# A change to a kernel

A Trainium2 kernel in Tile for eight cores. Each change is traced through the code before it is run; then its result is given, and at the end why.

## The inputs

From the reference program:

~~~python
kernel_name = 'mk_xattn_seq_d1_seqx_r4_6f484b'
~~~

The reference program's inputs, by name, type and shape, before any split over the cores:

~~~text
x: bfloat16 [16, 256, 256]
ctx_1024: bfloat16 [16, 256, 256]
L0_xattn_sa_wq: bfloat16 [256, 256]
L0_xattn_sa_bq: bfloat16 [256]
L0_xattn_sa_wk: bfloat16 [256, 256]
L0_xattn_sa_bk: bfloat16 [256]
L0_xattn_sa_wv: bfloat16 [256, 256]
L0_xattn_sa_bv: bfloat16 [256]
L0_xattn_sa_wo: bfloat16 [256, 256]
L0_xattn_sa_bo: bfloat16 [256]
L0_xattn_ca_wq: bfloat16 [256, 256]
L0_xattn_ca_bq: bfloat16 [256]
L0_xattn_ca_wk: bfloat16 [256, 256]
L0_xattn_ca_bk: bfloat16 [256]
L0_xattn_ca_wv: bfloat16 [256, 256]
L0_xattn_ca_bv: bfloat16 [256]
L0_xattn_ca_wo: bfloat16 [256, 256]
L0_xattn_ca_bo: bfloat16 [256]
L0_xattn_ln1_g: bfloat16 [256]
L0_xattn_ln1_b: bfloat16 [256]
L0_xattn_ln2_g: bfloat16 [256]
L0_xattn_ln2_b: bfloat16 [256]
L0_xattn_ln3_g: bfloat16 [256]
L0_xattn_ln3_b: bfloat16 [256]
L0_xattn_router_w: bfloat16 [256, 8]
L0_xattn_router_b: bfloat16 [8]
L0_xattn_e_w1: bfloat16 [8, 256, 1024]
L0_xattn_e_b1: bfloat16 [8, 1024]
L0_xattn_e_w2: bfloat16 [8, 1024, 256]
L0_xattn_e_b2: bfloat16 [8, 256]
~~~

## The kernel

This version passes the check below. Parts that the changes do not touch are left out, as marked.

~~~python
from concourse import bass, mybir
import concourse.tile as tile
from concourse.libnrt import PhysicalAddress, get_dma_mask_from_physical, logical_to_physical_core_id
from concourse.masks import make_identity
F32 = mybir.dt.float32
BF = mybir.dt.bfloat16
F16 = mybir.dt.float16
I32 = mybir.dt.int32
U32 = mybir.dt.uint32
ACT = mybir.ActivationFunctionType
ALU = mybir.AluOpType
AX = mybir.AxisListType
ET = mybir.EngineType
H, HD, D, FF, E = 16, 16, 256, 1024, 8
SHIFT = 20.0
REC_LO, REC_HI = 1e-30, 1e28
def input_shard_spec():
    c = ("core_a", "core_b", "hbm")
    return {"x": (c, None, None), "ctx_1024": (c, None, None)}
def kernel(tc, ins, outs):
    nc = tc.nc
    P = 128
    NT = 4
    T = NT * P
    NS = 2 * T
    out = outs[0]
    I = lambda n: ins["L0_xattn_" + n]
    import contextlib
    with contextlib.ExitStack() as st:
        cp = st.enter_context(tc.sbuf_pool(name="const", bufs=1))
        wk = st.enter_context(tc.sbuf_pool(name="work", bufs=2))
        aps = contextlib.ExitStack()
        pa = aps.enter_context(tc.psum_pool(name="psa", bufs=2))
        ident = cp.tile([P, P], BF, name="ident")
        make_identity(nc, ident[:])
        ones = cp.tile([P, P], BF, name="ones")
        nc.vector.memset(ones[:], 1.0)
        msk = cp.tile([P, 8], F32, name="msk")
# ... lines 39 to 43 left out
        mhalf = cp.tile([P, 2], F32, name="mhalf")
        nc.vector.memset(mhalf[:], -0.5)
        shiftc = cp.tile([P, 1], F32, name="shiftc")
        nc.vector.memset(shiftc[:], -SHIFT)
        e0 = cp.tile([P, P], BF, name="e0")
        nc.vector.memset(e0[:], 0.0)
        nc.vector.memset(e0[0:1, :], 1.0)
        def load_w(name, eng):
            t = cp.tile([P, 2, D], BF, name="w_" + name)
            eng.dma_start(out=t[:], in_=I(name).rearrange("(a p) f -> p a f", p=P))
            return t
        tload = cp.tile([1, 1], F32, name="tload")
        nc.scalar.activation(tload[:], shiftc[0:1, :], ACT.Exp)
        x_sb = cp.tile([P, NT, D], BF, name="in_x")
        c_sb = cp.tile([P, NT, D], BF, name="in_c")
        xv = ins["x"].rearrange("b (i p) d -> p b i d", p=P)
        cv = ins["ctx_1024"].rearrange("b (i p) d -> p b i d", p=P)
        W = {}
        bc = {}
        def load_bc(n, eng, width=D):
            t = cp.tile([P, width], BF, name="bc_" + n)
            eng.dma_start(out=t[:], in_=I(n)[:].partition_broadcast(P))
            bc[n] = t
        cols0 = cp.tile([6, P], BF, name="cols0")
        COLS_A = ("ca_bq", "ln1_g", "ln1_b", "ln2_g", "ln2_b")
        colsA = cp.tile([10, P], BF, name="colsA")
        colsB = cp.tile([64, P], BF, name="colsB")
        def load_col(t, j, n, eng):
            eng.dma_start(out=t[2 * j:2 * j + 2, :], in_=I(n).rearrange("(a p) -> a p", p=P))
        nc.sync.dma_start(out=x_sb[:, 0:2], in_=xv[:, 0])
        load_col(cols0, 1, "sa_bk", nc.scalar)
        W["sa_wk"] = load_w("sa_wk", nc.sync)
        load_col(cols0, 0, "sa_bq", nc.scalar)
        W["sa_wq"] = load_w("sa_wq", nc.sync)
        nc.scalar.dma_start(out=x_sb[:, 2:4], in_=xv[:, 1])
        W["sa_wv"] = load_w("sa_wv", nc.sync)
        load_bc("sa_bv", nc.sync)
        nc.sync.dma_start(out=c_sb[:, 0:2], in_=cv[:, 0])
        nc.sync.dma_start(out=c_sb[:, 2:4], in_=cv[:, 1])
        W["ca_wk"] = load_w("ca_wk", nc.sync)
        load_col(cols0, 2, "ca_bk", nc.sync)
        W["sa_wo"] = load_w("sa_wo", nc.sync)
        load_bc("sa_bo", nc.sync)
        rw = cp.tile([P, 2, E], BF, name="rw")
        b2 = cp.tile([E, D], BF, name="b2")
        W["ca_wq"], W["ca_wo"], W["ca_wv"] = (cp.tile([P, 2, D], BF, name="w_" + n) for n in ("ca_wq", "ca_wo", "ca_wv"))
        for n, w in (("ca_bv", D), ("ca_bo", D), ("ln3_g", D), ("ln3_b", D), ("router_b", E)):
            bc[n] = cp.tile([P, w], BF, name="bc_" + n)
        def load_rest():
            for j, n in enumerate(COLS_A):
                load_col(colsA, j, n, nc.sync)
            nc.sync.dma_start(out=W["ca_wq"][:], in_=I("ca_wq").rearrange("(a p) f -> p a f", p=P))
        def load_rest2():
            for n in ("ca_wv", "ca_wo"):
                nc.sync.dma_start(out=W[n][:], in_=I(n).rearrange("(a p) f -> p a f", p=P))
                if n == "ca_wv":
                    nc.sync.dma_start(out=bc["ca_bv"][:], in_=I("ca_bv")[:].partition_broadcast(P))
            for n in ("ca_bo", "router_b", "ln3_g", "ln3_b"):
                nc.sync.dma_start(out=bc[n][:], in_=I(n)[:].partition_broadcast(P))
            nc.sync.dma_start(out=rw[:], in_=I("router_w").rearrange("(a p) e -> p a e", p=P))
            nc.sync.dma_start(out=b2[:], in_=I("e_b2")[:, :])
            nc.sync.dma_start(out=colsB[:], in_=I("e_b1").rearrange("e (a p) -> (e a) p", p=P))
        w1 = [cp.tile([P, 2, FF], BF, name=f"w1_{e}") for e in range(E)]
        w2 = [cp.tile([P, 8, D], BF, name=f"w2_{e}") for e in range(E)]
        st.enter_context(tc.manual_schedule(engines={ET.PE, ET.Activation, ET.DVE, ET.Pool}))
        ident16 = cp.tile([P, P], F16, name="ident16")
        tri = cp.tile([P, P], BF, name="tri")
        iota_s = cp.tile([P, T], F16, name="iota_s")
        iota_e = cp.tile([P, E], F32, name="iota_e")
        sid = cp.tile([P, NS // P], F32, name="sid")
        def late_consts():
            nc.gpsimd.tensor_copy(ident16[:], ident[:])
            nc.gpsimd.affine_select(out=tri[:], in_=ones[:], compare_op=ALU.is_gt, fill=0.0,
                                    base=0, pattern=[[1, P]], channel_multiplier=-1)
            nc.gpsimd.iota(iota_s[:], pattern=[[1, T]], base=1, channel_multiplier=0,
                           allow_small_or_imprecise_dtypes=True)
            nc.gpsimd.iota(iota_e[:], pattern=[[1, E]], base=0, channel_multiplier=0,
                           allow_small_or_imprecise_dtypes=True)
            nc.gpsimd.iota(sid[:], pattern=[[P, NS // P]], base=1, channel_multiplier=1,
                           allow_small_or_imprecise_dtypes=True)
            nc.gpsimd.memset(Vc[:, :, :, HD:HD + 1], 1.0)
        cneg = cp.tile([P, 4, P], BF, name="cneg")
        nc.vector.memset(cneg[:], 0.0)
        nc.gpsimd.affine_select(out=cneg[:], in_=cneg[:], compare_op=ALU.is_ge, fill=-1.0e30, base=0,
                                pattern=[[0, 4], [1, P]], channel_multiplier=-1)
        colS = cp.tile([P, 6], F32, name="colS")
        colA = cp.tile([P, 10], F32, name="colA")
        colB = cp.tile([P, 64], F32, name="colB")
        CB = {n: 2 * j for j, n in enumerate(("sa_bq", "sa_bk", "ca_bk") + COLS_A)}
        def col(n, g):
            k = CB[n] + g
            return colS[:, k:k + 1] if k < 6 else colA[:, k - 6:k - 5]
        def cols_T(src, n, dst):
            ps = pa.tile([P, n], BF, name="pcol", tag="M")
            nc.tensor.transpose(ps[:], src, ident[:n, :n])
            nc.vector.tensor_copy(dst, ps[:])
        def pair_T(src, dst, b, act=False):
            ps = pa.tile([P, 2, 2, P], BF, name="tp", tag="M")
            for i in range(2):
                for a in range(2):
                    nc.tensor.transpose(ps[:, a, i, :], src[:, 2 * b + i, a * P:(a + 1) * P], ident[:])
            o = dst[:, :, b * 256:(b + 1) * 256]
            i = ps[:].rearrange("p a i t -> p a (i t)")
            if act:
                nc.scalar.copy(o, i)
            else:
                nc.vector.tensor_copy(o, i)
        def proj_T(wt, srcT, g, tsl, dst, bias, act=False):
            n = tsl.stop - tsl.start
            ps = pa.tile([P, 512], F32, name="pj", tag="M")
            for a in range(2):
                nc.tensor.matmul(ps[:, :n], lhsT=wt[:, a, g * P:(g + 1) * P], rhs=srcT[:, a, tsl],
                                 start=(a == 0), stop=(a == 1))
            if act:
                nc.scalar.activation(dst, ps[:, :n], ACT.Identity, bias=bias)
            else:
                nc.vector.tensor_scalar(out=dst, in0=ps[:, :n], scalar1=bias, scalar2=None, op0=ALU.add)
        def proj_V(wt, srcT, V, bv, b):
            ps = pa.tile([P, 2, D], F32, name="pv", tag="M")
            for i in range(2):
                for a in range(2):
                    nc.tensor.matmul(ps[:, i, :], lhsT=srcT[:, a, (2 * b + i) * P:(2 * b + i + 1) * P],
                                     rhs=wt[:, a, :], start=(a == 0), stop=(a == 1))
            nc.vector.tensor_tensor(out=V[:, 2 * b:2 * b + 2, :, 0:HD],
                                    in0=ps[:].rearrange("p i (h e) -> p i h e", h=H),
                                    in1=bv[:].rearrange("p (h e) -> p h e", h=H).unsqueeze(1).to_broadcast(
                                        [P, 2, H, HD]), op=ALU.add)
        att = contextlib.ExitStack()
        ap_ = att.enter_context(tc.sbuf_pool(name="attn", bufs=1))
        xT = ap_.tile([P, 2, T], BF, name="xT")
        cT = ap_.tile([P, 2, T], BF, name="cT")
        Qs = ap_.tile([P, 2, T], BF, name="Qs")
        Qc = ap_.tile([P, 2, T], BF, name="Qc")
        Kb = [ap_.tile([P, 2, T], BF, name=f"Kb{k}") for k in range(2)]
        Ks32 = ap_.tile([P, H, T // 2], F32, name="Ks")
        Ks = Ks32[:].bitcast(BF)
        Kc32 = ap_.tile([P, H, T // 2], F32, name="Kc")
        Kc = Kc32[:].bitcast(BF)
        Vs = ap_.tile([P, NT, H, HD + 1], BF, name="Vs")
        Vc = ap_.tile([P, NT, H, HD + 1], BF, name="Vc")
        x1T = ap_.tile([P, 2, T], BF, name="x1T")
        recs = cp.tile([P, 2 * NT, H], F32, name="recs")
        x2 = cp.tile([P, NT, D], BF, name="x2")
        x2T = cp.tile([P, 2, T], BF, name="x2T")
# ... lines 188 to 191 left out
        yst32 = [cp.tile([P, 2, T // 2], F32, name=f"yst{k}") for k in range(3)]
        yst = [t[:].bitcast(BF) for t in yst32]
        def mask_heads(b, heads, eng):
            c = slice(b * 256, b * 256 + 256)
            for h in heads:
                o, i, m = Ks[:, h, c], Kb[0][:, h // 8, c], msk[:, h % 8:h % 8 + 1]
                if eng is nc.vector:
                    eng.tensor_scalar(out=o, in0=i, scalar1=m, scalar2=None, op0=ALU.mult)
                else:
                    eng.tensor_tensor(out=o, in0=i, in1=m.to_broadcast([P, 256]), op=ALU.mult)
        def spread(K, kb, js, c):
            v = K.rearrange("p (g j) t -> p j g t", j=8)
            for j in js:
                r = slice(HD * j, HD * j + HD)
                nc.sync.dma_start(out=v[r, j, :, c], in_=kb[r, :, c])
        def load_experts():
            for e in range(E):
                nc.sync.dma_start(out=w1[e][:], in_=I("e_w1")[e].rearrange("(a p) f -> p a f", p=P))
                nc.sync.dma_start(out=w2[e][:], in_=I("e_w2")[e].rearrange("(a p) d -> p a d", p=P))
        ORDER = (1, 0, 3, 2)
        class Post:
            def __init__(self, i, O, wo, bo, res, g, bb, dstT, tail):
                self.__dict__.update(i=i, O=O, wo=wo, bo=bo, res=res, g=g, bb=bb, dstT=dstT, tail=tail,
                                     ps=None, mv=None)
                rec = recs[:, ORDER.index(i) + (0 if wo is W["sa_wo"] else NT), :]
                nc.vector.reciprocal(rec, O[:, :, HD])
                self.on = wk.tile([P, D], BF, name="on")
                nc.vector.tensor_tensor(out=self.on[:].rearrange("p (h e) -> p h e", h=H), in0=O[:, :, 0:HD],
                                        in1=rec.unsqueeze(2).to_broadcast([P, H, HD]), op=ALU.mult)
            def tr(self):
                self.oT = wk.tile([P, 2, P], BF, name="oT")
                ps = pa.tile([P, 2, P], BF, name="tp", tag="S" if self.tail else "M")
                for a in range(2):
                    nc.tensor.transpose(ps[:, a, :], self.on[:, a * P:(a + 1) * P], ident[:])
                nc.vector.tensor_copy(self.oT[:], ps[:])
            def pre(self):
                if self.ps is None:
                    self.ps = pa.tile([P, D], F32, name="pw", tag="O" if self.tail else "M")[:]
                nc.tensor.matmul(self.ps, lhsT=e0[:], rhs=bc[self.bo][:], start=True, stop=False)
                self.res(self.ps, self.i)
            def wo_(self):
# ... lines 233 to 236 left out
                if self.mv is None:
                    self.mv = wk.tile([P, 2], F32, name="mv", tag="mvt" if self.tail else "mv")
                    self.rstd = wk.tile([P, 1], F32, name="rstd", tag="rst" if self.tail else "rstd")
                stats = wk.tile([P, 6], F32, name="stats")
                if not self.tail:
                    r = wk.tile([P, D], F32, name="r", bufs=3)
# ... lines 243 to 249 left out
            def z_(self):
                self.z = wk.tile([P, D], BF, name="z")
                nc.vector.tensor_scalar(out=self.z[:], in0=self.ps, scalar1=self.mv[:, 0:1],
                                        scalar2=self.rstd[:], op0=ALU.subtract, op1=ALU.mult)
            def trz(self):
                if self.tail:
                    pss = [pa.tile([P, P], BF, name="tz", tag="S")[:] for a in range(2)]
                else:
                    t = pa.tile([P, 2, P], BF, name="tz", tag="M")
                    pss = [t[:, a, :] for a in range(2)]
                for a in range(2):
                    nc.tensor.transpose(pss[a], self.z[:, a * P:(a + 1) * P], ident[:])
                for a in range(2):
                    o = self.dstT[:, a, self.i * P:(self.i + 1) * P]
                    if self.tail and a == 0:
                        nc.scalar.activation(o, pss[a], ACT.Identity, bias=col(self.bb, a), scale=col(self.g, a))
                    else:
                        nc.vector.tensor_scalar(out=o, in0=pss[a], scalar1=col(self.g, a), scalar2=col(self.bb, a),
                                                op0=ALU.mult, op1=ALU.add)
        def res_sa(ps, i):
            nc.tensor.matmul(ps, lhsT=ident[:], rhs=x_sb[:, i, :], start=False, stop=False)
        def res_ca(ps, i):
            for a in range(2):
                nc.tensor.matmul(ps[:, a * P:(a + 1) * P], lhsT=x1T[:, a, i * P:(i + 1) * P], rhs=ident[:],
                                 start=False, stop=False)
        def q_ca(i):
            ps = pa.tile([P, 2, P], F32, name="pq", tag="M")
            for g in range(2):
                for a in range(2):
                    nc.tensor.matmul(ps[:, g, :], lhsT=W["ca_wq"][:, a, g * P:(g + 1) * P],
                                     rhs=x1T[:, a, i * P:(i + 1) * P], start=(a == 0), stop=(a == 1))
            for g in range(2):
                nc.vector.tensor_scalar(out=Qc[:, g, i * P:(i + 1) * P], in0=ps[:, g, :],
                                        scalar1=col("ca_bq", g), scalar2=None, op0=ALU.add)
        def warm(n):
            ps = pa.tile([P, 512], F32, name="warm", tag="S")
            for _ in range(n):
                nc.tensor.matmul(ps[:], lhsT=ident[:], rhs=w1[0][:, 0, 0:512], start=True, stop=True)
        lg = cp.tile([P, NT, E], F32, name="lg")
        mx = cp.tile([P, NT, 8], F32, name="mx")
        ix = cp.tile([P, NT, 8], U32, name="ix")
        def logits(i):
            plg = pa.tile([P, E], F32, name="plg", tag="M")
            for a in range(2):
                nc.tensor.matmul(plg[:], lhsT=x2T[:, a, i * P:(i + 1) * P], rhs=rw[:, a, :],
                                 start=(a == 0), stop=(a == 1))
            nc.vector.tensor_tensor(out=lg[:, i], in0=plg[:], in1=bc["router_b"][:], op=ALU.add)
            nc.vector.max(mx[:, i, :], lg[:, i, :])
            nc.vector.max_index(ix[:, i, :], mx[:, i, :], lg[:, i, :])
        def x2_rows(i, act=False):
            ps = pa.tile([P, 2, P], BF, name="tx", tag="M")
            for a in range(2):
                nc.tensor.transpose(ps[:, a, :], x2T[:, a, i * P:(i + 1) * P], ident[:])
            src = ps[:].rearrange("p a d -> p (a d)")
            if act:
                nc.scalar.copy(x2[:, i, :], src)
            else:
                nc.vector.tensor_copy(x2[:, i, :], src)
        PE_MASK = (1,)
        units = []
        for Q, K, V, causal in ((Qs, Ks, Vs, True), (Qc, Kc, Vc, False)):
            for i in ORDER:
                kts = (0,) if causal and i % 2 == 0 else (0, 1)
                nh = 8 // len(kts)
                for u in range(H // nh):
                    units.append((Q, K, V, causal, i, kts, range(u * nh, u * nh + nh)))
        NU = len(units)
        pt, Ot = {}, {}
        def scores(n):
            Q, K, V, causal, i, kts, heads = units[n]
            S = pa.tile([P, 1024], F32, name="S", tag="S")
            w = len(heads) * P
            by_pe = causal and i in PE_MASK
            if by_pe:
                for c in range((len(kts) - 1) * w, len(kts) * w, 512):
                    nc.tensor.matmul(S[:, c:c + 512], lhsT=ident[:], rhs=cneg[:].rearrange("p a q -> p (a q)"),
                                     start=True, stop=False, skip_group_check=True)
            for kt in kts:
                for j, h in enumerate(heads):
                    k0 = (i // 2) * 256 + kt * P
                    c = kt * w + j * P
                    nc.tensor.matmul(S[:, c:c + P], lhsT=K[:, h, k0:k0 + P],
                                     rhs=Q[:, h // 8, i * P:(i + 1) * P],
                                     start=not (by_pe and kt == kts[-1]), stop=True, skip_group_check=True)
            p = ap_.tile([P, len(kts), len(heads), P], BF, name="p", tag="p", bufs=6)
            pt[n] = p
            nc.scalar.activation(p[:].rearrange("p k h q -> p (k h q)"), S[:], ACT.Exp, bias=shiftc[:], scale=0.25)
        def causal_mask(n):
            Q, K, V, causal, i, kts, heads = units[n]
            if causal and i not in PE_MASK:
                pm = pt[n][:, len(kts) - 1]
                nc.gpsimd.affine_select(out=pm, in_=pm, compare_op=ALU.is_ge, fill=0.0, base=0,
                                        pattern=[[0, len(heads)], [1, P]], channel_multiplier=-1)
        def av(n):
            Q, K, V, causal, i, kts, heads = units[n]
            if heads[0] == 0:
                Ot[causal, i] = pa.tile([P, H * (HD + 1)], F32, name="o", tag="O")
            O = Ot[causal, i][:].rearrange("p (h e) -> p h e", h=H)
            p = pt.pop(n)
            for j, h in enumerate(heads):
                for kt in kts:
                    nc.tensor.matmul(O[:, h, :], lhsT=p[:, kt, j, :], rhs=V[:, 2 * (i // 2) + kt, h, :],
                                     start=(kt == 0), stop=(kt == kts[-1]))
            return O if heads[-1] == H - 1 else None
        def make_post(causal, i, O, tail=False):
            if causal:
                return Post(i, O, W["sa_wo"], "sa_bo", res_sa, "ln1_g", "ln1_b", x1T, tail)
            return Post(i, O, W["ca_wo"], "ca_bo", res_ca, "ln2_g", "ln2_b", x2T, tail)
        full = slice(0, T)
        b0, b1 = slice(0, 256), slice(256, 512)
        def pre_warm(n):
            t = pa.tile([P, P], F32, name="pw0", tag="S")
            for _ in range(n):
                nc.tensor.matmul(t[:], lhsT=ones[:], rhs=ones[:], start=True, stop=True)
        pre_warm(24)
        pair_T(x_sb, xT, 0)
        cols_T(cols0[0:4], 4, colS[:, 0:4])
        pre_warm(4)
        proj_T(W["sa_wk"], xT, 0, b0, Kb[0][:, 0, b0], col("sa_bk", 0), act=True)
        mask_heads(0, range(0, 4), nc.vector)
        proj_T(W["sa_wq"], xT, 0, b0, Qs[:, 0, b0], col("sa_bq", 0), act=True)
        proj_T(W["sa_wk"], xT, 1, b0, Kb[0][:, 1, b0], col("sa_bk", 1), act=True)
        scores(0)
        mask_heads(0, range(4, 8), nc.vector)
        proj_T(W["sa_wq"], xT, 1, b0, Qs[:, 1, b0], col("sa_bq", 1))
        pair_T(x_sb, xT, 1)
        mask_heads(0, range(8, 12), nc.vector)
        scores(1)
        proj_T(W["sa_wk"], xT, 0, b1, Kb[0][:, 0, b1], col("sa_bk", 0), act=True)
        proj_T(W["sa_wk"], xT, 1, b1, Kb[0][:, 1, b1], col("sa_bk", 1), act=True)
        spread(Ks, Kb[0], range(4, 8), b1)
        load_rest()
        todo = {n: [] for n in range(NU + 8)}
        early = {n: [] for n in range(NU + 8)}
        first = {n: [] for n in range(NU + 8)}
        def at(n, f, *args, **kw):
            todo[n].append(lambda: f(*args, **kw))
        ck = lambda g, b: (W["ca_wk"], cT, g, b, Kb[1][:, g, b], col("ca_bk", g))
        at(0, late_consts)
        at(0, mask_heads, 0, range(12, 16), nc.vector)
        at(0, proj_V, W["sa_wv"], xT, Vs, bc["sa_bv"], 0)
        at(1, mask_heads, 1, range(8, 12), nc.gpsimd)
        at(1, proj_T, W["sa_wq"], xT, 0, b1, Qs[:, 0, b1], col("sa_bq", 0))
        at(1, mask_heads, 1, range(0, 4), nc.vector)
        at(2, proj_T, W["sa_wq"], xT, 1, b1, Qs[:, 1, b1], col("sa_bq", 1))
        at(2, cols_T, cols0[:], 6, colS[:])
        at(3, pair_T, c_sb, cT, 0)
        at(4, proj_T, *ck(0, b0))
        at(5, proj_T, *ck(1, b0))
        at(5, spread, Kc, Kb[1], range(8), b0)
        at(5, load_rest2)
        at(6, cols_T, colsA[:], 10, colA[:])
        at(6, proj_V, W["sa_wv"], xT, Vs, bc["sa_bv"], 1)
        at(11, pair_T, c_sb, cT, 1)
        at(12, proj_T, *ck(0, b1))
        at(13, proj_T, *ck(1, b1))
        at(13, spread, Kc, Kb[1], range(8), b1)
        at(13, load_experts)
        at(12, proj_V, W["ca_wv"], cT, Vc, bc["ca_bv"], 0)
        at(16, proj_V, W["ca_wv"], cT, Vc, bc["ca_bv"], 1)
        for k in range(3):
            at(13 + k, nc.gpsimd.memset, yst32[k][:], 0.0)
        at(20, cols_T, colsB[:], 64, colB[:])
        def schedule_post(n, causal, i, O):
            post = make_post(causal, i, O)
            pl = lambda k, f, *a: first[n + k].append(lambda: f(*a))
            pl(1, post.tr)
            if causal and i == ORDER[0]:
                pl(2, post.wo_)
                pl(4, post.z_)
                pl(5, post.trz)
                early[n + 6].append(lambda: q_ca(i))
            elif causal and i == ORDER[1]:
                pl(3, post.wo_)
                pl(5, post.z_)
                pl(6, post.trz)
                early[n + 7].append(lambda: q_ca(i))
            elif causal:
                pl(2, post.wo_)
                pl(4, post.z_)
                pl(5, post.trz)
                pl(6, q_ca, i)
            else:
                k = 1 if i == ORDER[2] else 0
                pl(2, post.wo_)
                pl(4 - k, post.z_)
                pl(5 - k, post.trz)
                pl(6 - k, logits, i)
                pl(6 - k, x2_rows, i)
        def run_units():
            nxt = 0
            for n in range(NU):
                for f in early[n]:
                    f()
                if n + 2 < NU:
                    scores(n + 2)
                causal_mask(n)
                while nxt <= n - (2 if units[nxt][3] and units[nxt][4] not in PE_MASK else 1):
                    O = av(nxt)
                    if O is not None:
                        schedule_post(n, units[nxt][3], units[nxt][4], O)
                    nxt += 1
                for f in first[n] + todo[n]:
                    f()
        ixf = cp.tile([P, 2, NT], F32, name="ixf")
        M12 = cp.tile([P, 2, NT, E], BF, name="M12")
        C12 = cp.tile([P, 2, NT, E], BF, name="C12")
        M = cp.tile([P, NT, E], BF, name="M")
        C = cp.tile([P, NT, E], BF, name="C")
        ex = cp.tile([P, NT, 8], F32, name="ex")
        toti = cp.tile([1, 2, E], I32, name="toti")
        sme = cp.tile([P, NT], F32, name="sme")
        dp = cp.tile([P, NT], F32, name="dp")
        p1 = cp.tile([P, NT, E], F32, name="p1")
        tot = cp.tile([P, E], F32, name="tot")
        ie_b = iota_e[:].unsqueeze(1).unsqueeze(1).to_broadcast([P, 2, NT, E])
        ix_b = ixf[:].unsqueeze(3).to_broadcast([P, 2, NT, E])
        def routing():
            nc.vector.tensor_copy(ixf[:], ix[:, :, 0:2].rearrange("p i k -> p k i"))
            nc.vector.tensor_tensor(out=M12[:], in0=ie_b, in1=ix_b, op=ALU.is_equal)
            nc.vector.tensor_tensor(out=M[:], in0=M12[:, 0], in1=M12[:, 1], op=ALU.add)
            nc.gpsimd.tensor_tensor(out=ex[:], in0=mx[:], in1=mx[:, :, 0:1].to_broadcast([P, NT, 8]),
                                    op=ALU.subtract)
            nc.scalar.activation(ex[:], ex[:], ACT.Exp)
            ptot = pa.tile([P, 2, E], F32, name="ptot", tag="M")
            for i in range(NT):
                nc.tensor.matmul(ptot[:, 0, :], lhsT=ones[:], rhs=M[:, i], start=(i == 0), stop=(i == NT - 1))
            ppos = pa.tile([P, NT, E], F32, name="ppos", tag="M")
            for i in range(NT):
                for j in range(i + 1):
                    nc.tensor.matmul(ppos[:, i, :], lhsT=(tri if j == i else ones)[:], rhs=M[:, j, :],
                                     start=(j == 0), stop=(j == i))
            nc.vector.tensor_tensor(out=C12[:], in0=ie_b, in1=ix_b, op=ALU.is_gt)
            nc.vector.tensor_scalar(out=toti[:, 0, :], in0=ptot[0:1, 0, :], scalar1=1.0, scalar2=float(T),
                                    op0=ALU.max, op1=ALU.min)
            nc.vector.tensor_tensor(out=C[:], in0=C12[:, 0], in1=C12[:, 1], op=ALU.add)
            nc.vector.tensor_reduce(out=sme[:], in_=ex[:], axis=AX.X, op=ALU.add)
            nc.vector.tensor_tensor(out=dp[:], in0=ex[:, :, 1], in1=ex[:, :, 0], op=ALU.subtract)
            nc.vector.scalar_tensor_tensor(out=p1[:], in0=ppos[:], scalar=1.0, in1=M[:],
                                           op0=ALU.add, op1=ALU.mult)
            nc.vector.reciprocal(sme[:], sme[:])
            nc.vector.tensor_tensor(out=dp[:], in0=dp[:], in1=sme[:], op=ALU.mult)
            nc.scalar.activation(dp[:], dp[:], ACT.Exp)
            poff = pa.tile([P, E], F32, name="poff", tag="M")
            for i in range(NT):
                nc.tensor.matmul(poff[:], lhsT=ones[:], rhs=C[:, i], start=(i == 0), stop=(i == NT - 1))
            return poff
        def routing_end(poff):
            nc.vector.tensor_copy(tot[:], poff[:])
            nc.vector.tensor_scalar(out=toti[:, 1, :], in0=poff[0:1, :], scalar1=0.0, scalar2=float(NS),
                                    op0=ALU.max, op1=ALU.min)
            nc.vector.tensor_scalar(out=toti[:, 1, E - 1:E], in0=poff[0:1, E - 1:E], scalar1=float(NS - T),
                                    scalar2=float(NS), op0=ALU.max, op1=ALU.min)
        okt = cp.tile([P, 2 * NT * H], BF, name="okt")
        ok1 = cp.tile([P, 2 * NT * H], BF, name="ok1")
        bad = cp.tile([1, 1], I32, name="bad")
        low = cp.tile([1, 1], F32, name="low")
        def guard(lo, hi):
            r = recs[:, lo:hi, :].rearrange("p i h -> p (i h)")
            o = okt[:, lo * H:hi * H]
            nc.gpsimd.tensor_scalar(out=ok1[:, lo * H:hi * H], in0=r, scalar1=REC_LO, scalar2=None, op0=ALU.is_ge)
            nc.gpsimd.tensor_scalar(out=o, in0=r, scalar1=REC_HI, scalar2=None, op0=ALU.is_le)
            nc.gpsimd.tensor_tensor(out=o, in0=o, in1=ok1[:, lo * H:hi * H], op=ALU.mult)
        def guard_mm():
            pg = pa.tile([1, 2 * NT * H], F32, name="pg", tag="S")
            nc.tensor.matmul(pg[:], lhsT=ones[:, 0:1], rhs=okt[:], start=True, stop=True)
            return pg
        def guard_flag(pg):
            nc.vector.tensor_reduce(out=low[:], in_=pg[:], axis=AX.X, op=ALU.min)
            nc.vector.tensor_scalar(out=bad[:], in0=low[:], scalar1=P - 0.5, scalar2=None, op0=ALU.is_lt)
        def exact():
            cmask = ex_.tile([P, 3 * P], F32, name="cmask")
# ... lines 522 to 524 left out
            for Q, K, V, wo, bo, g_, b_, dstT, causal in (
                    (Qs, Ks, Vs, W["sa_wo"], "sa_bo", "ln1_g", "ln1_b", x1T, True),
                    (Qc, Kc, Vc, W["ca_wo"], "ca_bo", "ln2_g", "ln2_b", x2T, False)):
                with tc.For_i(0, NT, 1) as k:
                    i = (k + ORDER[-1] + 1) % NT
                    q0 = i * P
                    b = i // 2
                    qt = ex_.tile([P, 2, P], BF, name="qt")
                    nc.vector.tensor_copy(qt[:], Q[:, :, bass.ds(q0, P)])
                    on = ex_.tile([P, D], BF, name="on_x")
                    with tc.For_i(0, 8, 1) as j:
                        kj = ex_.tile([P, 2, 2 * P], BF, name="kj")
                        kv = K.rearrange("p (g r) t -> p g (r t)", g=2)
                        nc.vector.tensor_copy(kj[:], kv[:, :, bass.ds(j * T + b * (2 * P), 2 * P)])
                        vj = ex_.tile([P, 2, 2, HD + 1], BF, name="vj")
# ... lines 540 to 544 left out
                        S = pa.tile([P, 2, 2 * P], F32, name="Sx", tag="S")
                        for g in range(2):
                            nc.tensor.matmul(S[:, g, :], lhsT=qt[:, g, :], rhs=kj[:, g, :], start=True, stop=True)
                        sc = ex_.tile([P, 2, 2 * P], F32, name="sc")
                        nc.vector.tensor_scalar(out=sc[:], in0=S[:], scalar1=0.25, scalar2=None, op0=ALU.mult)
                        if causal:
                            for g in range(2):
                                nc.vector.tensor_tensor(out=sc[:, g], in0=sc[:, g],
                                                        in1=cmask[:, bass.ds(P - (i % 2) * P, 2 * P)], op=ALU.add)
                        top = ex_.tile([P, 2], F32, name="top")
# ... lines 555 to 557 left out
                        pb = ex_.tile([P, 2, 2 * P], BF, name="pb")
                        nc.scalar.activation(pb[:], sc[:], ACT.Exp)
                        pT_ = pa.tile([P, 2, 2, P], BF, name="pT", tag="M")
# ... lines 561 to 563 left out
                        pT = ex_.tile([P, 2, 2, P], BF, name="pTs")
                        nc.vector.tensor_copy(pT[:], pT_[:])
                        O = pa.tile([P, 2, HD + 1], F32, name="ox", tag="M")
# ... lines 567 to 570 left out
                        rec = ex_.tile([P, 2], F32, name="rec_x")
# ... lines 572 to 575 left out
                    oT = ex_.tile([P, 2, P], BF, name="oT_x")
                    tp = pa.tile([P, 2, P], BF, name="tp_x", tag="M")
# ... lines 578 to 580 left out
                    ps = pa.tile([P, D], F32, name="pw_x", tag="M")
                    nc.tensor.matmul(ps[:], lhsT=e0[:], rhs=bc[bo][:], start=True, stop=False)
                    if causal:
                        xr = ex_.tile([P, D], BF, name="xr")
                        nc.vector.tensor_copy(xr[:], x_sb[:].rearrange("p i d -> p (i d)")[:, bass.ds(i * D, D)])
                        nc.tensor.matmul(ps[:], lhsT=ident[:], rhs=xr[:], start=False, stop=False)
                    else:
                        x1 = ex_.tile([P, 2, P], BF, name="x1")
# ... lines 589 to 594 left out
                    stats = ex_.tile([P, 6], F32, name="stats_x")
                    mv = ex_.tile([P, 2], F32, name="mv_x")
                    rstd = ex_.tile([P, 1], F32, name="rstd_x")
                    nc.vector.bn_stats(stats[:], ps[:])
                    nc.vector.bn_aggr(mv[:], stats[:])
                    nc.vector.tensor_scalar(out=rstd[:], in0=mv[:, 1:2], scalar1=1e-5, scalar2=None, op0=ALU.add)
                    nc.gpsimd.tensor_tensor(out=rstd[:], in0=rstd[:], in1=mhalf[:, 0:1], op=ALU.pow)
                    z = ex_.tile([P, D], BF, name="z_x")
                    nc.vector.tensor_scalar(out=z[:], in0=ps[:], scalar1=mv[:, 0:1], scalar2=rstd[:],
                                            op0=ALU.subtract, op1=ALU.mult)
                    tz = pa.tile([P, 2, P], BF, name="tz_x", tag="M")
                    for a in range(2):
                        nc.tensor.transpose(tz[:, a, :], z[:, a * P:(a + 1) * P], ident[:])
                    y = ex_.tile([P, 2, P], BF, name="y_x")
                    for a in range(2):
                        nc.vector.tensor_scalar(out=y[:, a, :], in0=tz[:, a, :], scalar1=col(g_, a),
                                                scalar2=col(b_, a), op0=ALU.mult, op1=ALU.add)
                    nc.vector.tensor_copy(dstT[:, :, bass.ds(q0, P)], y[:])
                    if causal:
                        pq = pa.tile([P, 2, P], F32, name="pq_x", tag="M")
                        qn = ex_.tile([P, 2, P], BF, name="qn")
                        for g in range(2):
                            for a in range(2):
                                nc.tensor.matmul(pq[:, g, :], lhsT=W["ca_wq"][:, a, g * P:(g + 1) * P],
                                                 rhs=y[:, a, :], start=(a == 0), stop=(a == 1))
                            nc.vector.tensor_scalar(out=qn[:, g, :], in0=pq[:, g, :], scalar1=col("ca_bq", g),
                                                    scalar2=None, op0=ALU.add)
                        nc.vector.tensor_copy(Qc[:, :, bass.ds(q0, P)], qn[:])
                    else:
                        plg = pa.tile([P, E], F32, name="plg_x", tag="M")
                        for a in range(2):
                            nc.tensor.matmul(plg[:], lhsT=y[:, a, :], rhs=rw[:, a, :], start=(a == 0),
                                             stop=(a == 1))
                        lgx = ex_.tile([P, E], F32, name="lgx")
                        mxx = ex_.tile([P, 8], F32, name="mxx")
                        ixx = ex_.tile([P, 8], U32, name="ixx")
                        nc.vector.tensor_tensor(out=lgx[:], in0=plg[:], in1=bc["router_b"][:], op=ALU.add)
                        nc.vector.max(mxx[:], lgx[:])
                        nc.vector.max_index(ixx[:], mxx[:], lgx[:])
                        nc.vector.tensor_copy(mx[:].rearrange("p i k -> p (i k)")[:, bass.ds(i * 8, 8)], mxx[:])
                        nc.vector.tensor_copy(ix[:].rearrange("p i k -> p (i k)")[:, bass.ds(i * 8, 8)], ixx[:])
                        px = pa.tile([P, 2, P], BF, name="px_x", tag="M")
                        for a in range(2):
                            nc.tensor.transpose(px[:, a, :], y[:, a, :], ident[:])
                        nc.vector.tensor_copy(x2[:].rearrange("p i d -> p (i d)")[:, bass.ds(i * D, D)],
                                              px[:].rearrange("p a d -> p (a d)"))
            nc.vector.tensor_copy(last.on[:], on[:])
            last.tr()
            last.wo_()
        why = "flags, counts and offsets are clamped on the vector engine before the load"
        at(NU - 1, guard, 0, 2 * NT - 1)
        run_units()
        O = av(NU - 1)
        last = make_post(False, ORDER[-1], O, tail=True)
        guard(2 * NT - 1, 2 * NT)
        for f in first[NU] + todo[NU]:
            f()
        last.tr()
        pg = guard_mm()
        guard_flag(pg)
        last.wo_()
        for n in range(NU + 1, NU + 8):
            for f in first[n] + todo[n]:
                f()
        redo = nc.values_load(bad[0:1, 0:1], min_val=0, max_val=1, skip_runtime_bounds_check_because=why)
        with tc.sbuf_pool(name="exact", bufs=1) as ex_:
            with tc.If(redo != 0, preferred_fallthrough_block=False):
                exact()
        warm(2)
        last.z_()
        last.trz()
        logits(ORDER[-1])
        x2_rows(ORDER[-1], act=True)
        warm(2)
        poff = routing()
        routing_end(poff)
        warm(3)
        att.close()
        rt = st.enter_context(tc.sbuf_pool(name="route", bufs=1, reuse_waits="tile"))
        def regs(eng, row):
            _, vals = nc.values_load_multi_w_load_instructions(
                toti[0:1, row, :], engines=[eng], min_val=0 if row else 1, max_val=NS if row else T,
                skip_runtime_bounds_check_because=why)
            return vals
        cnt_pe = regs(ET.PE, 0)
        cnt_act = regs(ET.Activation, 0)
        cnt_dve = regs(ET.DVE, 0)
        shp = {}
        def shape_regs(e):
            r = nc.tensor.shape_register(e)
            nc.tensor.move_shape([r], [[(1, cnt_pe[e])]])
            a = nc.scalar.shape_register(e)
            nc.scalar.move_shape([a], [[(1, cnt_act[e])]])
            v = nc.vector.shape_register(e)
            nc.vector.move_shape([v], [[(1, cnt_dve[e])]])
            shp[e] = (r, a, v)
        NST = NS // P
        yT = rt.tile([P, 2, NS + T], BF, name="yT")
        sel, pd, xg, hT, py = {}, {}, {}, {}, {}
        def open_pp():
            aps.close()
            return st.enter_context(tc.psum_pool(name="psm", bufs=2, reuse_waits="tile"))
        def make_sel(e):
            v = shp[e][2]
            sel[e] = wk.tile([P, NT, T], BF, name="sel", tag="sel", bufs=2)
            for i in range(NT):
                nc.vector.tensor_scalar(out=sel[e][:, i, :].shape_from_register(v),
                                        in0=iota_s[:].shape_from_register(v),
                                        scalar1=p1[:, i, e:e + 1], scalar2=None, op0=ALU.is_equal)
        def disp_mm(e, a, i):
            r = shp[e][0]
            if i == 0:
                pd[e, a] = pp.tile([P, 512], F32, name=f"pd{a}", tag=f"D{a}", bufs=1)
            nc.tensor.matmul(pd[e, a][:].shape_from_register(r), lhsT=x2[:, i, a * P:(a + 1) * P],
                             rhs=sel[e][:, i, :].shape_from_register(r), start=(i == 0), stop=(i == NT - 1))
        def disp_cp(e, a):
            v = shp[e][2]
            xg[e, a] = wk.tile([P, T], BF, name=f"xg{a}", tag=f"xg{a}", bufs=2)
            nc.vector.tensor_copy(xg[e, a][:].shape_from_register(v), pd[e, a][:].shape_from_register(v))
        def l1(e, ft):
            r, a_, _ = shp[e]
            if ft == 0:
                hT[e] = wk.tile([P, 8, T], BF, name="hT", tag="hT", bufs=2)
            ps = pp.tile([P, 512], F32, name="ph", tag="M", bufs=4)
            for a in range(2):
                nc.tensor.matmul(ps[:, :].shape_from_register(r), lhsT=w1[e][:, a, ft * P:(ft + 1) * P],
                                 rhs=xg[e, a][:].shape_from_register(r), start=(a == 0), stop=(a == 1))
            nc.scalar.activation(hT[e][:, ft, :].shape_from_register(a_), ps[:, :].shape_from_register(a_),
                                 ACT.Gelu, bias=colB[:, e * 8 + ft:e * 8 + ft + 1])
        def l2(e, ft):
            r = shp[e][0]
            if ft == 0:
                py[e] = pp.tile([P, 2, 512], F32, name="py", tag="S", bufs=1)
            for a in range(2):
                nc.tensor.matmul(py[e][:, a, :].shape_from_register(r), lhsT=w2[e][:, ft, a * P:(a + 1) * P],
                                 rhs=hT[e][:, ft, :].shape_from_register(r), start=(ft == 0), stop=(ft == 7))
        def y_out(e):
            a_ = shp[e][1]
            for a in range(2):
                nc.scalar.activation(yst[e % 3][:, a, :].shape_from_register(a_),
                                     py[e][:, a, :].shape_from_register(a_), ACT.Copy)
        def y_place(e):
            nc.vector.tensor_copy(yT[:, :, bass.ds(off_last if e == E - 1 else off_dve[e], T)], yst[e % 3])
        Comb = rt.tile([P, NST, T], BF, name="Comb")
        def comb_parts(s, eng):
            c0 = rt.tile([P, 2, T], BF, name="c0", tag="c0" if eng is nc.vector else "c1", bufs=2)
            yield eng.tensor_scalar(out=c0[:], in0=srow[:], scalar1=sid[:, s:s + 1], scalar2=None, op0=ALU.is_equal)
            yield eng.tensor_tensor(out=c0[:], in0=c0[:], in1=wrow[:], op=ALU.mult)
            yield eng.tensor_tensor(out=Comb[:, s, :], in0=c0[:, 0], in1=c0[:, 1], op=ALU.add)
        def row(src, idn, dst, k):
            ps = pp.tile([P, 512], F32, name="prow", tag="M", bufs=4)
            for i in range(NT):
                nc.tensor.matmul(ps[:, i * P:(i + 1) * P], lhsT=src[:, k, i:i + 1].to_broadcast([P, P]),
                                 rhs=idn[:], start=True, stop=True)
            nc.vector.tensor_copy(dst[:, k, :], ps[:])
# ... lines 750 to 757 left out
        make_sel(1)
        off_dve = regs(ET.DVE, 1)
        off_last = nc.values_load(toti[0:1, 1, E - 1:E], engines=[ET.DVE], min_val=NS - T, max_val=NS,
                                  skip_runtime_bounds_check_because=why)
        for e in range(2, E):
            shape_regs(e)
        wts = rt.tile([P, 2, NT], F32, name="wts")
        wd2 = rt.tile([P, 2, NT, E], F32, name="wd2")
        wd = rt.tile([P, NT, E], BF, name="wd")
        sm = rt.tile([P, 2, NT, E], F32, name="sm")
        slot = rt.tile([P, 2, NT], F32, name="slot")
        wts16 = rt.tile([P, 2, NT], BF, name="wts16")
        slot16 = rt.tile([P, 2, NT], F16, name="slot16")
        srow = rt.tile([P, 2, T], F16, name="srow")
        wrow = rt.tile([P, 2, T], BF, name="wrow")
        wdT = rt.tile([E, NT, P], BF, name="wdT")
        p2 = rt.tile([P, NT, E], F32, name="p2")
        def prep():
            nc.vector.tensor_scalar(out=wts[:, 0], in0=dp[:], scalar1=1.0, scalar2=None, op0=ALU.add)
            nc.vector.reciprocal(wts[:, 0], wts[:, 0])
            nc.vector.tensor_tensor(out=wts[:, 1], in0=dp[:], in1=wts[:, 0], op=ALU.mult)
            nc.vector.tensor_copy(wts16[:], wts[:])
            nc.gpsimd.tensor_tensor(out=p2[:], in0=p1[:], in1=tot[:].unsqueeze(1).to_broadcast([P, NT, E]),
                                    op=ALU.add)
            nc.gpsimd.tensor_tensor(out=sm[:], in0=M12[:], in1=p2[:].unsqueeze(1).to_broadcast([P, 2, NT, E]),
                                    op=ALU.mult)
            nc.gpsimd.tensor_tensor(out=wd2[:], in0=M12[:], in1=wts[:].unsqueeze(3).to_broadcast([P, 2, NT, E]),
                                    op=ALU.mult)
            nc.gpsimd.tensor_tensor(out=wd[:], in0=wd2[:, 0], in1=wd2[:, 1], op=ALU.add)
        def prep2():
            nc.vector.tensor_reduce(out=slot[:], in_=sm[:], axis=AX.X, op=ALU.add)
            nc.vector.tensor_copy(slot16[:], slot[:])
        def prep_wd():
            pwt = pp.tile([E, NT, P], BF, name="pwt", tag="M", bufs=4)
            for i in range(NT):
                nc.tensor.transpose(pwt[:, i, :], wd[:, i, :], ident[:])
            nc.vector.tensor_copy(wdT[:], pwt[:])
        ysb = rt.tile([P, NST, D], BF, name="ysb")
        pc = {}
        def y_rows(s):
            ps = pp.tile([P, 2, P], BF, name="pyt", tag=f"D{s % 2}", bufs=1)
            for a in range(2):
                nc.tensor.transpose(ps[:, a, :], yT[:, a, s * P:(s + 1) * P], ident[:])
            psv = ps[:].rearrange("p a d -> p (a d)")
            if s % 2:
                nc.vector.tensor_copy(ysb[:, s, :], psv)
            else:
                nc.scalar.copy(ysb[:, s, :], psv)
        def combine_head(i):
            pc[i] = pp.tile([P, 512], F32, name="pc", tag="M", bufs=4)[:, :D]
            nc.tensor.matmul(pc[i], lhsT=ident[:], rhs=x2[:, i, :], start=True, stop=False)
            nc.tensor.matmul(pc[i], lhsT=wdT[:, i, :], rhs=b2[:], start=False, stop=False)
        def combine(i, tiles):
            for s in tiles:
                nc.tensor.matmul(pc[i], lhsT=Comb[:, s, i * P:(i + 1) * P], rhs=ysb[:, s, :],
                                 start=False, stop=(s == NST - 1))
# ... lines 814 to 818 left out
        for e in range(E + 1):
            for ft in range(8):
                if e + 1 < E and ft < 4:
                    for k in (2 * ft, 2 * ft + 1):
                        disp_mm(e + 1, k // 4, k % 4)
# ... lines 824 to 827 left out
                if e >= 1:
                    for g in L2_AT.get(ft, ()):
                        l2(e - 1, g)
                if e >= 2 and combs and ft == 3:
                    cur = comb_parts(combs.pop(0), nc.vector)
                    next(cur)
                if ft == 4 and e + 2 < E:
                    make_sel(e + 2)
                if ft in (5, 6) and e >= 2:
                    next(cur, None)
                if ft == 5 and e == 0:
                    prep()
                if ft == 7 and e == 0:
                    prep2()
                if e == 1 and ft in (1, 3):
                    row(slot16, ident16, srow, ft // 2)
                if e == 1 and ft in (5, 7):
                    row(wts16, ident, wrow, (ft - 5) // 2)
                if e >= 2 and ft in (1, 5):
                    next(pool_c, None)
                if ft == 6 and e == 2:
                    prep_wd()
                if e == E and ft < NT:
                    combine_head(ft)
                if e == E and ft >= 4:
                    y_rows(ft - 4)
            if e >= 1:
# ... lines 855 to 865 left out
        mine = [rt.tile([P, D], BF, name=f"mine{i}") for i in range(NT)]
        every = [rt.tile([P, 8, D], BF, name=f"every{i}") for i in range(NT)]
        ov = out.rearrange("(r b) (i p) d -> p r (b i) d", r=8, p=P)
        def send_tile(cc, k):
            for arm in tc.SwitchCoreId([ET.Pool, ET.SP]):
                rank = arm.logical % 8
                def phys(r):
                    return logical_to_physical_core_id(arm.logical - rank + r, arm.node_id_4, trn_type="TRN2")
                if rank == 0:
# ... lines 875 to 878 left out
                    nc.sync.dma_start(out=ov[:, 1:8, k, :], in_=every[k][:, 1:8, :])
                else:
                    to = phys(0)
                    pa = PhysicalAddress.from_phys(to, node_id=arm.node_id_4)
                    cc.remote_dma(every[k][:, rank, :], mine[k][:], remote_sem=cc.sems[k], pid=pa.pnc,
                                  routing_id=pa.rid, dma_engine_mask=get_dma_mask_from_physical(arm.pa.phys, to))
        with tc.collective(replica_groups=[list(range(8))], shared_outs=[t[:] for t in every], sems=NT) as cc:
            mv3, rs3, tmp3 = {}, {}, {}
            for i in range(NT + 1):
                k = i - 1
                if i < NT:
                    ps = pc[i]
                    combine(i, range(half, NST))
                    st3 = wk.tile([P, 6], F32, name="st3")
                    nc.vector.bn_stats(st3[:], ps)
                    mv3[i] = wk.tile([P, 2], F32, name="mv3")
                    rs3[i] = wk.tile([P, 1], F32, name="rs3")
                    tmp3[i] = rt.tile([P, D], F32, name="tmp3", bufs=2)
# ... lines 897 to 909 left out
~~~

## The check

Each version is built for the chip and then run in the instruction-level simulator with its race detector on. The run must end, and the outputs must be finite and agree with the reference within bounds. A version can fail by a data race, a semaphore race, a deadlock, NaN or inf, wrong values, a read of memory that it has not written, or a refusal by the build. The simulator fills memory that was never written with NaN and refuses most reads of bytes that still belong to an earlier tile. Tile gives a tile its slot at its first write; tiles of one tag take their slots in the order in which the code first writes them, while other ready work may be reordered; a deadlock over slots is found when the kernel is built.

## Change 1, to the kernel above

~~~diff
--- before.py
+++ after.py
@@ -105,7 +105,6 @@
             nc.sync.dma_start(out=colsB[:], in_=I("e_b1").rearrange("e (a p) -> (e a) p", p=P))
         w1 = [cp.tile([P, 2, FF], BF, name=f"w1_{e}") for e in range(E)]
         w2 = [cp.tile([P, 8, D], BF, name=f"w2_{e}") for e in range(E)]
-        st.enter_context(tc.manual_schedule(engines={ET.PE, ET.Activation, ET.DVE, ET.Pool}))
         ident16 = cp.tile([P, P], F16, name="ident16")
         tri = cp.tile([P, P], BF, name="tri")
         iota_s = cp.tile([P, T], F16, name="iota_s")
@@ -398,7 +397,7 @@
         at(5, proj_T, *ck(1, b0))
         at(5, spread, Kc, Kb[1], range(8), b0)
         at(5, load_rest2)
-        at(6, cols_T, colsA[:], 10, colA[:])
+        at(4, cols_T, colsA[:], 10, colA[:])
         at(6, proj_V, W["sa_wv"], xT, Vs, bc["sa_bv"], 1)
         at(11, pair_T, c_sb, cT, 1)
         at(12, proj_T, *ck(0, b1))
@@ -412,30 +411,16 @@
         at(20, cols_T, colsB[:], 64, colB[:])
         def schedule_post(n, causal, i, O):
             post = make_post(causal, i, O)
-            pl = lambda k, f, *a: first[n + k].append(lambda: f(*a))
-            pl(1, post.tr)
-            if causal and i == ORDER[0]:
-                pl(2, post.wo_)
-                pl(4, post.z_)
-                pl(5, post.trz)
-                early[n + 6].append(lambda: q_ca(i))
-            elif causal and i == ORDER[1]:
-                pl(3, post.wo_)
-                pl(5, post.z_)
-                pl(6, post.trz)
-                early[n + 7].append(lambda: q_ca(i))
-            elif causal:
-                pl(2, post.wo_)
-                pl(4, post.z_)
-                pl(5, post.trz)
-                pl(6, q_ca, i)
+            pl = lambda f, *a: first[n + 1].append(lambda: f(*a))
+            pl(post.tr)
+            pl(post.wo_)
+            pl(post.z_)
+            pl(post.trz)
+            if causal:
+                pl(q_ca, i)
             else:
-                k = 1 if i == ORDER[2] else 0
-                pl(2, post.wo_)
-                pl(4 - k, post.z_)
-                pl(5 - k, post.trz)
-                pl(6 - k, logits, i)
-                pl(6 - k, x2_rows, i)
+                pl(logits, i)
+                pl(x2_rows, i)
         def run_units():
             nxt = 0
             for n in range(NU):
@@ -660,6 +645,7 @@
         with tc.sbuf_pool(name="exact", bufs=1) as ex_:
             with tc.If(redo != 0, preferred_fallthrough_block=False):
                 exact()
+        st.enter_context(tc.manual_schedule(engines={ET.PE, ET.Activation, ET.DVE, ET.Pool}))
         warm(2)
         last.z_()
         last.trz()
~~~

### Trace

1. The diff, in order.
 - Hunk 1: `manual_schedule` for PE, Activation, DVE and Pool no longer opens before `ident16`.
 - Hunk 2: `cols_T(colsA → colA)` moves from slot 6 to slot 4. It uses PSUM tag M and buffers `colsA`, `colA`.
 - Hunk 3: `schedule_post` puts every part of a post into `first[n + 1]`, and `early` is no longer filled. It touches tags M, O, the `wk` tags, `x1T`, `Qc`, `x2T`, `lg`, `mx`, `ix`, `x2`.
 - Hunk 4: the same `manual_schedule` opens after the `exact` pool closes, before `warm(2)`.
 No shape, pool or `bufs` value changes.

2. Unit numbers. Causal: i=1 has `kts=(0,1)`, `nh=4`, units 0–3; i=0 has `nh=8`, units 4–5; i=3 units 6–9; i=2 units 10–11. Cross: four units per i, 12–15, 16–19, 20–23, 24–27. NU is 28. The lag in `while nxt <= n - (2 if ... else 1)` is 2 only for causal i=0, 3, 2 (`PE_MASK = (1,)`; 3 is not in it).

3. Is `colA` written before `trz` reads it? `av(3)` runs at n=4 and returns O, so the first post's parts go into `first[5]`. Its `trz` at n=5 reads `col("ln1_g", a)`, k=6 and up, hence `colA`. At the old slot 6 the write would have come after the read in trace order. It is now in `todo[4]`, and `load_rest()`, which fills `colsA`, is called before `run_units`. The write of `colA` precedes its first read in the traced program.

4. Do the lists still execute what is appended? `schedule_post(n, ...)` runs inside the `while` of trip n and appends to `first[n+1]`, while trip n later iterates `first[n]`. Nothing is appended to a list already being run.
 - First: post i=1 made at n=4, run at n=5.
 - Middle: i=0, `av(5)` at n=7, run at 8; i=3, `av(9)` at 11, run at 12; i=2, `av(11)` at 13, run at 14.
 - Last in the loop: cross i=3, `av(23)` at n=24, run at 25. Cross i=2 finishes with `av(NU - 1)` outside and takes the unchanged tail path.
 Every post runs exactly once; the later loop over NU+1 to NU+7 finds empty lists.

5. Is `Qc` ready for the cross scores? `scores(12)` is written at n=10 and needs i=1, done at n=5. `scores(16)` at n=14 needs i=0, done at 8. `scores(20)` at 18 needs i=3, done at 12. `scores(24)` at 22 needs i=2, done at 14. The removal of `early` costs nothing: its only entries were the two `q_ca` calls, now in `first[5]` and `first[8]`.

6. Operands of the earlier posts. `q_ca(1)` at n=5 reads `W["ca_wq"]`, loaded by `load_rest`. `sa_wo` and `bc_sa_bo` load in the opening section. The first cross post runs at n=17 and reads `ca_wo`, `ca_bo`, `rw` and `router_b`, which `load_rest2` starts at n=5. Tile's tracked read-after-write dependencies cover these DMAs, so no timing assumption remains.

7. Can the bunched post deadlock on tag M (two slots)? In trace order: `tp` is copied to `oT` and ends; `pw` receives the bias, residual and projection; `tz` is read into `dstT`; `pq` is read into `Qc`; in a cross post `plg` and `tx` follow. Lines 233–236 and 243–249 of `wo_` are left out, so where `pw` is last read is not visible. Even if it lived until `z_`, one slot would remain for `tz`, and no `tp` is alive by then.

8. Does free reordering create a slot cycle that fixed order did not? Consider the earliest unfinished instruction in traced order. Its data comes from earlier, finished instructions. A slot it needs is held by an earlier tile of its tag, whose final uses precede it in a valid traced order. Since first writes of a tag stay in code order, no later tile of that tag can have taken the slot. For `p`, six slots: at trip n the live units run at most from n−2 to n+2, five. For `on`, posts are made at n=4, 7, 11, 13 and up, each consumed by the next trip, with two slots. No cycle forms.

9. PSUM flags under reordering. In `av`, all heads share one bank: 16 × 17 × 4 = 1088 bytes. The Trainium skill's PSUM page states that a first matmul clears the written-bits of the whole bank on its quadrants. If head 1's `start` fell between head 0's `kt=0` and `kt=1`, head 0 would lose a partial sum. Can it? Both matmuls of a head read the same `p` tile and a V pair written by the same `proj_V`, so they become ready together; and Tile's bank-level tracking keeps two TensorE accesses to one bank of one tensor in queue order. The same covers `proj_V`, `q_ca` and `pre`/`res_ca`. The question closes on that tracking rather than on the removed context.

10. `scores`: for i=1, `cneg` starts columns 512–1023, exactly bank 1; `kt=0` writes only bank 0 with `start=True`; `kt=1` adds in bank 1 with `start=False`. A clear in bank 0 does not reach bank 1. In the other units each region is a single matmul, so a neighbour's clear changes no data.

11. Semaphores and cross-engine order. Hunk 1 removes no explicit wait: the attention part has none printed, and Tile generates them from tile accesses. `Ks` and `Kc` are bitcasts of one tile each, so spread, masking and matmul reads belong to the same tracked tile. GpSimd `affine_select` on `pt[n]` has the ACT write before it and the PE read after it on that same tile.

12. The `exact` block is now automatically scheduled. It is partly left out. The printed part allocates from `ex_`, `pa` tags S and M, and `wk`; `If` is scheduled as one unit. `last.ps` and `last.mv` exist before it because `last.wo_()` is called first, so both branches leave written tiles for `last.z_()`.

13. The moved context. `st` still closes it after `rt` and `psm` and before `work` and `const`. `att.close()`, `aps.close()` and the pools with `reuse_waits="tile"` lie inside it, their tiles' accessors known by dependency. Nothing printed makes the boundary unsafe, though the builder's handling of a mid-kernel entry is not shown.

14. Weighing. No certain fault was found. The riskiest new access is the read of `colA` in `trz` at n=5, closed by `at(4, cols_T, colsA[:], 10, colA[:])`. Behind it stands the shared-bank accumulation in `av`, held by queue order within a bank. A slot deadlock or a builder refusal at the new boundary is the residual risk. The forecast is a pass, probably with different timing.

Verdict before the run: it passes the check (chance of passing: 75 in 100).

### Result

The version passed the check.

## Why change 1 passed

A near version read memory that it had not written, or went out of bounds:

~~~text
concourse.bass_interp.WorkerFailure: Worker process crashed during simulation: 1 (exit code 1), 2 (exit code 1), 3 (exit code 1), 4 (exit code 1), 5 (exit code 1), 6 (exit code 1), 7 (exit code 1), 8 (exit code 1)
Worker 1 raised RuntimeError: Attempt to read data for sbuf tensor colA_186 (id: 58) accessed memory that's uninitialized
(The other workers' errors are in this exception's `raised`, and on stderr.)
~~~

From that version to this one:

~~~diff
--- before.py
+++ after.py
@@ -398,5 +398,5 @@
         at(5, spread, Kc, Kb[1], range(8), b0)
         at(5, load_rest2)
-        at(6, cols_T, colsA[:], 10, colA[:])
+        at(4, cols_T, colsA[:], 10, colA[:])
         at(6, proj_V, W["sa_wv"], xT, Vs, bc["sa_bv"], 1)
         at(11, pair_T, c_sb, cT, 1)
~~~

The easiest place to break was the read of `colA` by the bunched post. `av(3)` runs at n=4, so the i=1 post's parts go to `first[5]`. There `trz` reads `col("ln1_g", a)` and `col("ln1_b", a)`, and `q_ca` reads `col("ca_bq", g)`; all three lie in `colA`. `for f in first[n] + todo[n]:` runs `first` ahead of `todo`, so the fill must stand at trip 4 or earlier. `at(4, cols_T, colsA[:], 10, colA[:])` puts it there.

The near version differs in that line alone: `at(6, ...)`. Its readers were traced before the writer, so no dependency could make them wait, and the simulator reported `sbuf tensor colA_186` as `uninitialized`. The message does not name the reading instruction; likely it is the first post's `trz`. The deciding rule comes from the code's trace order together with Tile's tracked dependencies: a read can wait only for a write traced before it.

The original kernel kept slot 6 safely because `pl(5, post.trz)` put that `trz` at trip 9.

On a chip. No chip run of this version is shown, and a pass in the simulator leaves that open.

The trace in hindsight. Step 3 decided it, and it foresaw the near version's fault at slot 6. Its "`col("ln1_g", a)`, k=6 and up" is loose: `CB` gives `ln1_g` k=8 and 9; k=6 is `ca_bq`, first read by `q_ca`. The same write covers both.

Step 9's "so they become ready together" is false for causal i=3: `pt[n][:, len(kts) - 1]` lets Pool rewrite only the kt=1 slice, so kt=0's input can be final earlier. The bank tracking cited there does close the question, though: it keeps two TensorE accesses to one bank of one tensor in queue order, with no wait.

The unit numbers, trips and five live `p` tiles recount correctly. Steps 7 and 12 rested partly on left-out lines. The pass settles, for the build and simulator, the doubts about slot deadlock and the moved `manual_schedule`.

To carry over. When deferred work is pulled into an earlier trip of a Python-driven schedule, check for each tile it reads that the writing call is traced earlier still, including the order of the lists inside one trip.
